# A change to a kernel

A Trainium2 kernel in raw Bass. Each change is traced through the code before it is run; then its result is given, and at the end why.

## The inputs

From the reference program:

~~~python
kernel_name = 'mk_conv_preact_d2_conv_nchw768_32eb48'
~~~

The reference program's inputs, by name, type and shape:

~~~text
x: float32 [2, 768, 64, 64]
L0_conv_in_proj_w: float32 [1536, 768]
L0_conv_conv_w: float32 [1536, 1, 3, 3]
L0_conv_conv_b: float32 [1536]
L0_conv_x_proj_w: float32 [56, 1536]
L0_conv_dt_w: float32 [1, 1536, 48]
L0_conv_dt_b: float32 [1, 1536]
L0_conv_A_log: float32 [1, 1536, 4]
L0_conv_D_param: float32 [1, 1536]
L0_conv_ln_g: float32 [1536]
L0_conv_ln_b: float32 [1536]
L0_conv_out_proj_w: float32 [768, 1536]
L1_conv_W_qkv: float32 [768, 768]
L1_conv_W_out: float32 [768, 768]
L1_conv_temp: float32 [12, 1]
~~~

## The kernel

This version passes the check below. Parts that the changes do not touch are left out, as marked.

~~~python
from contextlib import ExitStack
import concourse.bass as bass
from concourse import mybir
from concourse.alu_op_type import AluOpType as ALU
F32 = mybir.dt.float32
F32R = mybir.dt.float32r
ACT = mybir.ActivationFunctionType
AX = mybir.AxisListType
P = 128
EXPSET = "natural_log_exp_and_others"
SPSET = "softplus"
SILUSET = "silu_and_others"
def wait(eng, sem, value):
    if value > 0:
        eng.wait_ge(sem, value)
def mean_var(vec, v, nc, s, sums, squares, n, own, tmp, shift_scale, shift_bias):
# ... lines 17 to 21 left out
    nc.vector.tensor_scalar(own[:, 0:1], m, 1.0 / n, None, ALU.mult).then_inc(s, 1)
    nc.vector.tensor_scalar(q, q, r, 1.0 / n, ALU.mult, ALU.mult).then_inc(s, 1)
# ... lines 24 to 33 left out
def group_norm_scale(vec, pe, act, nc, s, stats, nstat, tmp, psum, quad, eps, scale, bias):
# ... lines 35 to 37 left out
    def vector_steps(v0, p0, a0):
# ... lines 39 to 57 left out
        nc.vector.tensor_scalar(lg, lg, -0.5, 1.5, ALU.mult, ALU.add).then_inc(v, 1)
# ... lines 59 to 61 left out
        nc.vector.tensor_scalar(bias, mean_g, scale, -1.0, ALU.mult, ALU.mult).then_inc(v, 1)
# ... lines 63 to 74 left out
def build(nc, x, win, wout, xpw, dtw, cw, cols, alog, wqkv, wo2, temp, quad_d, pick_d, sel_d, selb_d,
          ident_d, out):
    B, C, H, W = x.shape
    T = H * W
    ROWS = 8
    N = ROWS * W
    CPB = H // ROWS
    NCH = B * CPB
    XT = C // P
    K = win.shape[0]
    NT = NCH * K
    R = dtw.shape[0]
    NS = 4
    PW = W + 2
    XTR = x.rearrange("b (p t) h w -> b p t (h w)", t=XT)
    OUTR = out.rearrange("b (p t) h w -> b p t (h w)", t=XT)
    x1_d = nc.dram_tensor("x1_scratch", [B, P, XT, T], F32).ap()
    woc_d = nc.dram_tensor("wout_scratch", [XT, P, K, P], F32).ap()
    bc_d = nc.dram_tensor("bc_scratch", [NCH, 2 * NS, N], F32).ap()
    q_d = nc.dram_tensor("q_scratch", [B, XT, CPB, P, N], F32).ap()
    with ExitStack() as keep:
# ... lines 96 to 100 left out
        stats1 = sbk("stats1", [P, CPB * XT, 6])
# ... lines 102 to 104 left out
        shared = dict(B=B, C=C, T=T, N=N, ROWS=ROWS, W=W, CPB=CPB, NCH=NCH, XT=XT, K=K, NT=NT, R=R, NS=NS, PW=PW,
                      XTR=XTR, OUTR=OUTR, x1_d=x1_d, woc_d=woc_d, bc_d=bc_d, q_d=q_d, quad=quad, gsc=gsc, gbi=gbi,
                      stats1=stats1, sum1=sum1, sq1=sq1, gtmp=gtmp, win=win, wout=wout, xpw=xpw, dtw=dtw, cw=cw, cols=cols,
# ... lines 108 to 111 left out
def layer0(nc, g):
    (B, C, T, N, ROWS, W, CPB, NCH, XT, K, NT, R, NS, PW) = (
        g[n] for n in "B C T N ROWS W CPB NCH XT K NT R NS PW".split())
    XTR, x1_d, woc_d, bc_d = g["XTR"], g["x1_d"], g["woc_d"], g["bc_d"]
    quad, gsc, gbi, stats1, gtmp = g["quad"], g["gsc"], g["gbi"], g["stats1"], g["gtmp"]
    sum1, sq1 = g["sum1"], g["sq1"]
    DI = K * P
    with ExitStack() as ctx:
# ... lines 120 to 122 left out
        colt = sb("cols", [P, 5, K])
# ... lines 124 to 126 left out
        bm = sb("b_m", [P, XT])
        pick = sb("pick", [P, 2])
        ident0 = sb("ident0", [P, P])
# ... lines 130 to 133 left out
        convb, dtb, Dp, lng, lnb = (colt[:, n, :] for n in range(5))
        H2 = C // 2
        NB = T // 512
        NW, NO, NV, NX, NG, ND = 2, 2, 3, 2, 3, 5
        NU = 3 * K + 4
        HALF = K // 2
        WV = sb("win_v", [P, NW * XT * P + NV * (ROWS + 2) * PW])
        WR = WV[:, 0:NW * XT * P].rearrange("p (s t q) -> p s t q", s=NW, t=XT)
        OR = sb("wout_ring", [P, NO, HALF, P])
        VS = WV[:, NW * XT * P:].rearrange("p (s r w) -> p s r w", s=NV, r=ROWS + 2)
        HA = sb("halo", [P, K, 2, W])
        UY = sb("uy", [P, NU, N])
        BC = sb("bc", [P, 2 * NS, N])
        BB, CB = BC[:, 0:NS, :], BC[:, NS:2 * NS, :]
        XN = sb("xn", [P, XT, N + W])
        XR = sb("x_res", [P, NX, N])
        G = sb("g_ring", [P, NG, NS, N])
        DL = sb("delta", [P, ND, N])
        DU = sb("du", [P, N])
        SQ = sb("sq", [P, 2, N])
        LS = sb("ln_sums", [P, N])
        CT = sb("conv_part", [P, 2, N])
        RS = sb("ln_rstd", [P, N])
        XD = sb("x_dbl", [P, N])
# ... lines 158 to 162 left out
        p_dt, p_da = ps("p_dt", [P, 2, N]), ps("p_da", [P, 2, N])
# ... lines 164 to 166 left out
        s_win = [sem(f"s_win{n}") for n in range(NW)]
        s_wor = [sem(f"s_wor{n}") for n in range(NO)]
        s_xin, s_bw, s_b, s_c = sem("s_xin"), sem("s_bw"), sem("s_b"), [sem("s_c0"), sem("s_c1")]
        s_gv, s_gp, s_ga, s_st = sem("s_gv1"), sem("s_gp1"), sem("s_ga1"), sem("s_st1")
        s_xs = [sem(f"s_xst{n}") for n in range(4)]
        s_xrl = [sem(f"s_xrl{n}") for n in range(NX)]
        s_xrs = [sem(f"s_xrs{n}") for n in range(NX)]
        (s_xn, s_inp, s_row, s_rowev, s_vev, s_hin, s_hout, s_tap0, s_tap, s_silu, s_xp, s_xd, s_dt,
         s_delta, s_du, s_dbu, s_da, s_scan, s_scp, s_cm, s_skip,
         s_ns2, s_y, s_sq, s_ln, s_ls, s_rsb, s_e2, s_var, s_vare, s_lv, s_rs0, s_nt,
# ... lines 177 to 185 left out
        CL = NCH - 1
        S_PAIR = K * CL + L_SQ
        SLOTS = K * CL + S_LN + 3
        s_wol, s_opl, s_xll, s_xsl = sem("q_wol"), sem("q_opl"), sem("q_xll"), sem("q_xsl")
        s_set = sem("q_set")
# ... lines 191 to 197 stand in the diff
                  (dtt[0:R, :].rearrange("r (j p) -> r j p", p=P), dtw2[0]),
                  (dtt[64:64 + R, :].rearrange("r (j p) -> r j p", p=P), dtw2[1])]
# ... lines 200 to 209 stand in the diff
        def tile(S, lag):
            i = S - lag
            return i if 0 <= i < NT else None
        PAIRS = {0: (0,), 2: (2,), 4: (4, 6), 8: (8, 10)}
        def pairs_at(S):
            c, r = divmod(S - S_SP, K)
# ... lines 216 to 220 left out
        def chunk_at(S, rel):
            c, r = divmod(S - rel, K)
            return c if r == 0 and 0 <= c < NCH else None
        def half_at(S):
            c, e = divmod(S - S_OP, K)
            return (c, *divmod(e, 2)) if 0 <= c < CL else (None, None, None)
        def out_at(S, rel):
# ... lines 228 to 240 stand in the diff
            return i - 2 if i <= 2 * K else i - 1
        norm0_vector, norm0_tensor, norm0_scalar = group_norm_scale(
            nc.vector, nc.tensor, nc.scalar, nc, (s_gv, s_gp, s_ga), stats1[:], CPB * XT, gtmp, p_op, quad[:],
# ... lines 244 to 248 left out
        def zeros(i):
            b, r = divmod(i, CPB * K)
# ... lines 251 to 253 left out
        def cols_of(c):
            k = c % CPB
            lo = 0 if c == 0 else (ROWS * k + 1) * W
            hi = T if k == CPB - 1 else (ROWS * (k + 1) + 1) * W
            return lo, hi
# ... lines 259 to 262 left out
        def ucol(i):
            return UY[:, i % NU, :]
        TAPS = [(dy, dx) for dy in range(3) for dx in range(3) if (dy, dx) not in ((1, 1), (2, 1), (2, 2))]
        def last_bank(m):
            return (p_in[:], p_cv[:], p_dt[:, 0, :], p_dt[:, 1, :], p_op[:], p_ln[:])[m]
        def last_x(m):
            return UY[:, 32 + m, :]
        def norm_bank(c):
            return p_da[:] if c == CL else p_dt[:]
# ... lines 272 to 280 left out
        def load_x(eng, c):
            lo, hi = cols_of(c)
            wait(eng, s_inp, K * c)
            eng.dma_start(XN[:, :, 0:hi - lo], XTR[c // CPB, :, :, lo:hi]).then_inc(s_xin, 16)
            if joint(c):
                eng.dma_start(XN[:, :, N - W:N], XTR[c // CPB + 1, :, :, 0:W]).then_inc(s_xin, 16)
        with nc.Block() as block:
            @block.sync
            def _(sp):
                def load_win(i):
                    if i < NT:
                        wait(sp, s_inp, i - NW + 1)
                        sp.dma_start(WR[:, i % NW], g["win"][i % K]).then_inc(s_win[i % NW], 16)
                def load_wout(e):
                    if e < 2 * XT * CL + 4:
                        wait(sp, s_op, e - NO + 1)
                        m, h = divmod(e % (2 * XT), 2)
                        if e >= 2 * XT * CL:
# ... lines 299 to 334 stand in the diff
                    if r is not None:
                        c, m = divmod(r, XT)
                        b, k = divmod(c, CPB)
# ... lines 338 to 340 left out
                        sp.dma_start(XR[:, r % NX, :], XTR[b, :, m, k * N:(k + 1) * N])\
                          .then_inc(s_xrl[r % NX], 16)
                    r = out_at(S, S_OV + 2)
                    if r is not None:
                        c, m = divmod(r, XT)
                        b, k = divmod(c, CPB)
# ... lines 347 to 351 left out
                    c = chunk_at(S, S_XP[2] + 1)
                    if c is not None:
                        sp.wait_ge(s_xd, c + 1)
# ... lines 355 to 360 stand in the diff
                    c = chunk_at(S, 16)
                    if c is not None:
                        for h in range(2):
# ... lines 364 to 367 left out
                    if S == NT + 2:
# ... lines 369 to 371 left out
                        for m in range(4):
                            dst = WOA[:, m] if m < 2 else WOB[:, m - 2]
                            sp.dma_start(dst, woc_d[m]).then_inc(s_wol, 16)
                    if S == S_PAIR:
                        sp.wait_ge(s_op, 2 * XT * (CL - 1))
                        for m in range(XT):
                            sp.dma_start(last_x(m), XTR[B - 1, :, m, T - N:T]).then_inc(s_xll, 16)
                for e in range(SLOTS - S_OP + 1, 2 * XT * CL + 4):
                    load_wout(e)
                for r in range(XT * CL, XT * NCH):
                    sp.wait_ge(s_ov, r + 1)
                    sp.dma_start(x1_d[B - 1, :, r % XT, T - N:T], last_x(r % XT)).then_inc(s_xsl, 16)
                for n in range(NX):
                    sp.wait_ge(s_xrs[n], 16 * ((XT * CL - n + NX - 1) // NX))
                sp.wait_ge(s_xsl, 16 + 16 * XT)
            @block.tensor
            def _(pe):
                def delta_pair(i, S):
                    pe.wait_ge(s_xd, i // K + 1)
                    wait(pe, s_delta, i)
                    wait(pe, s_rstd, norms_before(S))
                    for h in range(2):
                        jj = (i % K) // 2
                        nc.tensor.matmul(p_dt[:, h, :], dtt[64 * h:64 * h + R, jj * P:(jj + 1) * P],
                                         XD[64 * h:64 * h + R, :], start=True, stop=True).then_inc(s_dt, 1)
                def first_row(i):
                    pe.wait_ge(s_win[i % NW], 16 * (i // NW + 1))
                    wait(pe, s_rowev, i)
                    for t in range(XT):
                        if i == 0:
                            pe.wait_ge(s_xn, t + 1)
                        last = nc.tensor.matmul(p_ln[:, 0:W], WR[:, i % NW, t, :], XN[:, t, 0:W],
                                                start=(t == 0), stop=(t == XT - 1))
                    last.then_inc(s_row, 1)
                def x_proj(c, q, S):
# ... lines 407 to 409 left out
                    for k in range(4 * q, 4 * q + 4):
                        h = k % 2
                        last = nc.tensor.matmul(p_dt[64 * h:64 * h + 64, 0, :], xpt[:, k, :], ucol(c * K + k),
                                                start=(k < 2), stop=(k >= K - 2))
                        if k >= K - 2:
                            last.then_inc(s_xp, 1)
                def in_proj(i, fold_of, pair_of, S):
                    c, j = divmod(i, K)
                    lo, hi = cols_of(c)
                    pe.wait_ge(s_win[i % NW], 16 * (i // NW + 1))
# ... lines 420 to 424 left out
                    n = N if joint(c) else hi - lo - off
                    for t in range(XT):
# ... lines 427 to 434 left out
                        last = nc.tensor.matmul(bank_in(i)[:, 0:n], WR[:, i % NW, t, :], XN[:, t, off:off + n],
                                                start=(t == 0), stop=(t == XT - 1))
                    last.then_inc(s_inp, 1)
                def fold_xproj(c):
                    pe.wait_ge(s_xe, c + 1)
                    nc.tensor.matmul(p_dt[:, 1, :], fold[:], XD[:], start=True, stop=True).then_inc(s_xf, 1)
                def out_proj(c, m, ks):
# ... lines 442 to 447 left out
                    for k in ks:
                        last = nc.tensor.matmul(p_op[:], OR[:, e % NO, k - h * HALF, :], ucol(c * K + k),
                                                start=(k == 0), stop=(k == K - 1))
                    if ks[-1] % HALF == HALF - 1:
                        last.then_inc(s_op, 1)
                def last_products(ms, ks):
                    if ks[0] == 0:
                        pe.wait_ge(s_wol, WST + 16 * 4)
                        if ms[0] == 0:
# ... lines 457 to 463 left out
                    for k in ks:
                        for m in ms:
                            w = WOA[:, m] if m < 2 else WOB[:, m - 2]
                            last = nc.tensor.matmul(last_bank(m), w[:, k, :], ucol(K * CL + k),
                                                    start=(k == 0), stop=(k == K - 1))
                            if k == K - 1:
                                last.then_inc(s_opl, 1)
                def last_out_proj(m):
                    for h in range(2):
                        e = 2 * XT * CL + 2 * (m - 4) + h
                        pe.wait_ge(s_wor[e % NO], 16 * (e // NO + 1))
                        for k in range(h * HALF, (h + 1) * HALF):
# ... lines 476 to 497 stand in the diff
                    if S == S_NORM1 + 1:
                        pe.wait_ge(s_gv, GN_V + 1)
                        nc.tensor.matmul(p_op[:, 0:1], quad[:], gtmp[:, 0:1], start=True, stop=True).then_inc(s_gp, 1)
# ... lines 501 to 512 left out
                    if len(pairs) == 1 and not inside:
                        delta_pair(pairs[0], S)
                    if new is not None and S % K:
# ... lines 516 to 524 stand in the diff
                    i = tile(S, L_SQ)
                    if i is not None and i % 2:
                        c, j = divmod(i, K)
# ... lines 528 to 531 left out
                        for h in range(2):
                            nc.tensor.matmul(p_y[h], ones32[:], ucol(i - 1 + h), start=(j == 1), stop=(j == K - 1))
                            nc.tensor.matmul(p_sq[h], ones32[:], SQ[:, h], start=(j == 1), stop=(j == K - 1))\
# ... lines 535 to 550 left out
                    if c is not None:
# ... lines 552 to 555 left out
                        for tb in range(N // P):
                            last = nc.tensor.matmul(norm_bank(c)[:, 0, 2 * tb:2 * tb + 2], LS[:, tb * P:(tb + 1) * P],
                                                    pick[:], start=True, stop=True)
                        last.then_inc(s_e2, 1)
                    c = chunk_at(S, S_LN + 1)
                    if c is not None:
                        pe.wait_ge(s_nt, 4 * (c + 1))
                        for tb in range(N // P):
                            last = nc.tensor.matmul(norm_bank(c)[:, 1, tb * P:(tb + 1) * P],
                                                    rst[:, tb:tb + 1].broadcast_to([P, P]), ident0[:],
                                                    start=True, stop=True)
                        last.then_inc(s_rsb, 1)
# ... lines 568 to 578 left out
                last_out_proj(4)
                last_out_proj(5)
            @block.scalar
            def _(act):
                nc.scalar.preload_act_table_set(EXPSET)
                act.wait_ge(s_zero, 1)
                act.wait_ge(s_wol, WIN)
                act.wait_ge(s_xll, PAR)
# ... lines 587 to 592 stand in the diff
                def load_norm(c):
                    lo, hi = cols_of(c)
                    b = c // CPB
                    o = XN[:, :, 0:hi - lo]
                    if c < 2:
                        src = o
                        if c == 0:
                            act.wait_ge(s_xin, 16)
                        else:
                            act.wait_ge(s_xsl, 16)
                            act.wait_ge(s_inp, K)
                            src = XRAW[:, 0:XT, 0:hi - lo]
                        for t in range(XT):
                            nc.scalar.activation(o[:, t], src[:, t], ACT.Identity, bias=gbi[:, 0:1], scale=gsc[:, 0:1])\
                              .then_inc(s_xn, 1)
                        return
# ... lines 609 to 615 left out
                def decay(i, n):
# ... lines 617 to 619 left out
                    nc.scalar.activation(p_da[:, n % 2, :], DL[:, i % ND, :], ACT.Exp,
                                         scale=At[:, j * NS + n:j * NS + n + 1]).then_inc(s_da, 1)
                def keep_state(i, p):
                    act.wait_ge(s_cm, NS * i + 2 * p + 2)
                    nc.scalar.activation(ST[:, i % K, 2 * p:2 * p + 2], p_da[:, :, N - 1], ACT.Copy).then_inc(s_scp, 1)
                def product(i, n):
                    wait(act, s_conv, 2 * (i - 1) + n + 1)
                    nc.scalar.activation(rows(CT[:, n]), win_view(i, 2, 1 + n), ACT.Copy,
                                         scale=cwt[:, i % K, 7 + n:8 + n]).then_inc(s_ct, 1)
                def row_out(i):
# ... lines 630 to 632 left out
                    nc.scalar.activation(VS[:, i % NV, 1, 1:1 + W], p_ln[:, 0:W], ACT.Copy).then_inc(s_rowev, 1)
                def silu(q):
                    act.wait_ge(s_conv, 8 * (q + 1))
                    o = UY[:, 4 * q % NU:4 * q % NU + 4, :]
                    nc.scalar.activation(o, o, ACT.Silu).then_inc(s_silu, 1)
                    nc.scalar.preload_act_table_set(EXPSET)
                def x_dbl_sums(c):
                    act.wait_ge(s_xp, 2 * (c + 1))
                    wait(act, s_bw, 16 * c)
                    nc.scalar.activation(XD[:], p_dt[:, 0, :], ACT.Copy).then_inc(s_xe, 1)
                def x_dbl(c):
                    act.wait_ge(s_xf, c + 1)
# ... lines 645 to 650 stand in the diff
                    nc.scalar.activation(DL[:, i % ND, :], p_dt[:, i % 2, :], ACT.Softplus,
                                         bias=dtb[:, i % K:i % K + 1]).then_inc(s_delta, 1)
                def evacuate(i):
                    c, j = divmod(i, K)
# ... lines 655 to 657 left out
                    if c > 0 and k == 0:
                        act.wait_ge(s_hout, houts(i - K))
                        nc.scalar.activation(VS[:, i % NV, 1, 1:1 + W], HA[:, j, 1], ACT.Copy).then_inc(s_hin, 1)
                    if k > 0:
                        act.wait_ge(s_hout, houts(i - K))
                        nc.scalar.activation(VS[:, i % NV, 0:2, 1:1 + W], HA[:, j], ACT.Copy)\
# ... lines 664 to 666 left out
                    nc.scalar.activation(VS[:, i % NV, 2:2 + nr, 1:1 + W], rows(bank_in(i)[:, 0:nr * W]), ACT.Copy)\
                      .then_inc(s_vev, 1)
                    if k < CPB - 1:
                        wait(act, s_hin, hins(i))
                        nc.scalar.activation(HA[:, j], rows(bank_in(i)[:, N - 2 * W:N]), ACT.Copy).then_inc(s_hout, 1)
                    elif c < CL:
                        wait(act, s_hin, hins(i))
                        nc.scalar.activation(HA[:, j, 1], bank_in(i)[:, N - W:N], ACT.Copy).then_inc(s_hout, 1)
                def norm1_shift():
                    own_m, own_v, dev, mean = gtmp[:, 0:1], gtmp[:, 1:2], gtmp[:, 2:3], gtmp[:, 3:4]
                    act.wait_ge(s_gp, GN_P + 1)
                    nc.scalar.activation(mean, p_op[:, 0:1], ACT.Copy).then_inc(s_ga, 1)
# ... lines 679 to 683 left out
                def norm1_scale():
# ... lines 685 to 687 left out
                    nc.scalar.activation(var, p_op[:, 1:2], ACT.Copy, bias=1e-5).then_inc(s_ga, 1)
# ... lines 689 to 695 left out
                    nc.scalar.activation(lg, t, ACT.Copy, scale=var).then_inc(s_ga, 1)
                    act.wait_ge(s_ga, GN_A + 9)
                    nc.scalar.activation(t, lg, ACT.Copy, bias=1.5, scale=-0.5).then_inc(s_ga, 1)
                    act.wait_ge(s_ga, GN_A + 10)
                    nc.scalar.activation(scale, t, ACT.Copy, scale=half).then_inc(s_ga, 1)
                    act.wait_ge(s_ga, GN_A + 11)
                    nc.scalar.activation(t, mean, ACT.Copy, scale=scale).then_inc(s_ga, 1)
                    act.wait_ge(s_ga, GN_A + 12)
                    nc.scalar.activation(bias, t, ACT.Copy, scale=-1.0).then_inc(s_ga, 1)
                for S in range(SLOTS):
# ... lines 706 to 712 left out
                    if c is not None:
                        act.wait_ge(s_rsb, c + 1)
                        wait(act, s_oa, XT * c)
                        nc.scalar.activation(RS[:], norm_bank(c)[:, 1, :], ACT.Copy).then_inc(s_rstd, 1)
# ... lines 717 to 737 left out
                    if i is not None:
                        act.wait_ge(s_y, i + 1)
                        wait(act, s_ln, 2 * (i // 2))
                        nc.scalar.activation(SQ[:, i % 2], ucol(i), ACT.Square).then_inc(s_sq, 1)
# ... lines 742 to 744 left out
                    if i is not None:
                        act.wait_ge(s_du, i + 1)
                        nc.scalar.activation(ucol(i), ucol(i), ACT.Copy, scale=Dp[:, i % K:i % K + 1])\
# ... lines 748 to 761 left out
                    if S % K == 0 and S < NT and S != K:
                        load_norm(S // K)
                    c = chunk_at(S, S_LN + 1)
# ... lines 765 to 771 stand in the diff
                        nc.scalar.preload_act_table_set(SPSET)
                        softplus(pairs[0])
                        softplus(pairs[0] + 1)
# ... lines 775 to 781 left out
                    if r is not None:
                        c, m = divmod(r, XT)
                        bb, k = divmod(c, CPB)
# ... lines 785 to 807 left out
                    if c is not None:
                        act.wait_ge(s_ln, K * (c + 1))
                        nc.scalar.activation(LS[:], p_ln[:], ACT.Copy).then_inc(s_ls, 1)
                    i = tile(S, L_SCAN)
# ... lines 812 to 819 stand in the diff
                        decay(i, 1)
                    if new is not None and S % K == 0:
                        if new == 0:
# ... lines 823 to 831 left out
            def _(pool):
                nc.gpsimd.memset(VS, 0.0).then_inc(s_zero, 1)
                pool.wait_ge(s_zero, 1)
                for S in range(SLOTS):
# ... lines 836 to 848 left out
                    if i is not None:
                        pool.wait_ge(s_delta, i + 1)
                        wait(pool, s_dbu, i)
                        nc.gpsimd.tensor_tensor(DU[:], DL[:, i % ND, :], ucol(i), ALU.mult).then_inc(s_du, 1)
                    if i is not None:
# ... lines 854 to 857 left out
                        nc.gpsimd.tensor_tensor(G[:, i % NG], DU[:].unsqueeze(1).broadcast_to([P, NS, N]),
                                                BB[:], ALU.mult).then_inc(s_dbu, 1)
# ... lines 860 to 874 left out
            def _(vec):
                def scan(i, n):
# ... lines 877 to 883 left out
                    bank = p_da[:, n % 2, :]
                    nc.vector.tensor_tensor_scan(bank, bank, G[:, i % NG, n, :], init, ALU.mult, ALU.add)\
                      .then_inc(s_scan, 1)
                def times_c(i, n):
                    vec.wait_ge(s_scan, NS * i + n + 1)
                    vec.wait_ge(s_c[n // 2], 16 * (i // K + 1))
                    nc.vector.tensor_tensor(G[:, i % NG, n], p_da[:, n % 2, :], CB[:, n], ALU.mult).then_inc(s_cm, 1)
                def tap(i, q):
                    dy, dx = TAPS[q]
                    c, j = divmod(i, K)
# ... lines 894 to 898 left out
                    if q == len(TAPS) - 1:
                        dst = ucol(i)
                        if i == 18:
                            vec.wait_ge(s_wol, WST)
                        if i >= NU:
                            cf, jf = divmod(i - NU, K)
                            vec.wait_ge(s_op, 2 * XT * cf + 2 * XT - (1 if jf < HALF else 0))
                    nc.vector.scalar_tensor_tensor(rows(dst), win_view(i, dy, dx),
                                                   cwt[:, j, 3 * dy + dx:3 * dy + dx + 1],
                                                   rows(p_cv[:]), ALU.mult, ALU.add).then_inc(s_tap, 1)
                def scale_out(r):
                    vec.wait_ge(s_op, 2 * r + 2)
                    vec.wait_ge(s_rstd, r // XT + 1)
                    nc.vector.tensor_tensor(p_op[:], p_op[:], RS[:], ALU.mult).then_inc(s_oa, 1)
                def residual_add(r):
                    m = r % XT
                    vec.wait_ge(s_oa, r + 1)
                    vec.wait_ge(s_xrl[r % NX], 16 * (r // NX + 1))
                    bb, k = divmod(r // XT, CPB)
# ... lines 918 to 934 stand in the diff
                                                       ALU.mult, ALU.subtract).then_inc(s_set, 1)
                nc.vector.memset(xpt[:], 0.0).then_inc(s_set, 1)
                nc.vector.memset(ones32[:], 1.0).then_inc(s_set, 1)
                nc.vector.memset(pick[0:64, 0:1], 0.0).then_inc(s_set, 1)
# ... lines 939 to 963 stand in the diff
                        scan(a, 1)
                        times_c(a, 0)
                        times_c(a, 1)
                    c = chunk_at(S, S_LN + 1)
                    if c is not None:
# ... lines 969 to 971 left out
                        nc.vector.tensor_tensor(tst[:, 1, :], tcol(c, 0), tst[:, 0, :], ALU.mult).then_inc(s_var, 1)
# ... lines 973 to 990 left out
                    if c is not None:
                        vec.wait_ge(s_rs0, c + 1)
                        nc.vector.tensor_tensor(tst[:, 3, :], tcol(c, 4), tst[:, 2, :], ALU.mult).then_inc(s_nt, 1)
                        vec.wait_ge(s_nt, 4 * c + 1)
                        nc.vector.tensor_tensor(tcol(c, 5), tcol(c, 4), tst[:, 3, :], ALU.mult).then_inc(s_nt, 1)
                        vec.wait_ge(s_nt, 4 * c + 2)
                        nc.vector.tensor_scalar(tst[:, 3, :], tcol(c, 5), -0.5, 1.5, ALU.mult, ALU.add)\
                          .then_inc(s_nt, 1)
                        vec.wait_ge(s_nt, 4 * c + 3)
                        nc.vector.tensor_tensor(rst[:], tcol(c, 4), tst[:, 3, :], ALU.mult).then_inc(s_nt, 1)
# ... lines 1001 to 1009 stand in the diff
                        vec.wait_ge(s_opl, PM + 2 * (m // 2) + m % 2 + 1)
                    else:
                        vec.wait_ge(s_op, 2 * XT * CL + 2 * (m - 4) + 2)
                    vec.wait_ge(s_rstd, NCH)
                    nc.vector.tensor_tensor(last_bank(m), last_bank(m), RS[:], ALU.mult).then_inc(s_oa, 1)
                def add_last(r):
# ... lines 1016 to 1018 left out
                    vec.wait_ge(s_xll, PAR + 16 * XT)
                    nc.vector.scalar_tensor_tensor(last_x(m), last_bank(m), bm[:, m:m + 1], last_x(m), ALU.add, ALU.add,
# ... lines 1021 to 1024 left out
def layer1(nc, g):
    (B, C, T, N, CPB, XT) = (g[n] for n in "B C T N CPB XT".split())
# ... lines 1027 to 1029 left out
    NH = 12
    TB = N // P
    NXH, NSQ, NJ, NRX, NXS = 10, 4, 3, 4, 3
    UC = B * CPB
    UNITS = 2 * UC
    with ExitStack() as ctx:
        def sb(name, shape, dtype=F32):
            return ctx.enter_context(nc.sbuf_tensor(name, shape, dtype))
        WX = sb("w_split", [P, XT, XT, 2, P], F32R)
        XH = sb("x_split", [P, NXH, 2, N], F32R)
        WW = sb("w_all", [P, XT, T])
        SQ = sb("w_sq", [P, NSQ, N])
        JK = sb("q_ring", [P, NJ, N])
        RX = sb("x1_ring", [P, NRX, N])
        LT = sb("logits_t", [P, N])
# ... lines 1045 to 1059 left out
        WR = RX[:].rearrange("p s n -> p (s n)")[:, 0:2 * C].rearrange("p (s q o) -> p s q o", s=2, q=XT)
# ... lines 1061 to 1084 left out
        def hi(h):
            return XH[:, h % NXH, 0, :]
        def lo(h):
# ... lines 1088 to 1107 left out
        with nc.Block() as block:
# ... lines 1109 to 1220 left out
            def _(pe):
                def logits(cc, tiles):
                    for t in tiles:
# ... lines 1224 to 1227 left out
                        last = nc.tensor.matmul(p_lt[32 * (t % 4):32 * (t % 4) + 32, :], lsel[:, t, :],
                                                SQ[:, n % NSQ, :], start=(t < 4), stop=(t >= 2),
                                                tile_position=(0, 32 * (t % 4)))
                    last.then_inc(s_lgp, len(tiles) // 2)
                def logits_by_token(cc):
                    pe.wait_ge(s_lt, cc + 1)
                    wait(pe, s_lz, cc)
                    for tb in range(TB):
                        last = nc.tensor.matmul(p_lg[:, tb * NH:(tb + 1) * NH], LT[:, tb * P:(tb + 1) * P], fsel[:],
                                                start=True, stop=True)
                    last.then_inc(s_tl, 1)
                def pi_by_head(cc):
# ... lines 1240 to 1242 left out
                    for tb in range(TB):
                        last = nc.tensor.transpose(p_pt[0:64, tb * P:(tb + 1) * P], pi[:, tb, :], ident[:])
                    last.then_inc(s_tp, 1)
# ... lines 1246 to 1251 left out
                def sum_by_channel(b):
                    pe.wait_ge(s_sh, b + 1)
                    for t in range(XT):
                        last = nc.tensor.matmul(p_sh[:, t:t + 1], f32(selb[0:NH, t * P:(t + 1) * P]),
                                                sh[:, b, CPB:CPB + 1], start=True, stop=True)
                    last.then_inc(s_sp, 1)
# ... lines 1258 to 1314 left out
                def products(u, ms):
                    for q in range(XT):
                        h = XT * u + q
                        for m in ms:
# ... lines 1319 to 1328 left out
                            last = nc.tensor.matmul(bank(m), WX[:, m, q, 1, :], hi(h), start=False,
                                                    stop=(q == XT - 1))
                            if q == XT - 1:
                                last.then_inc(s_acc, 1)
                        if ms[-1] == XT - 1 and q < XT - 1:
                            last.then_inc(s_mm, 1)
# ... lines 1335 to 1347 left out
            def _(act):
                def split_wqkv(m):
                    act.wait_ge(s_wq[m], 16)
                    nc.scalar.activation(WX[:, m, :, 0, :], WRAW[:, :, m * P:(m + 1) * P], ACT.Copy).then_inc(s_wh, 1)
                def split_wo(m):
                    act.wait_ge(s_wor[m % 2], 16 * (m // 2 + 1))
                    act.wait_ge(s_acc, XT * (UC - 1) + m + 1)
                    nc.scalar.activation(WX[:, m, :, 0, :], WR[:, m % 2], ACT.Copy).then_inc(s_oh, 1)
                def prepare(u, q):
# ... lines 1357 to 1365 left out
                    else:
# ... lines 1367 to 1371 left out
                        nc.scalar.activation(hi(h), raw(h), ACT.Copy).then_inc(s_hi, 1)
# ... lines 1373 to 1381 left out
                def square(cc, t):
# ... lines 1383 to 1387 left out
                    nc.scalar.activation(SQ[:, n % NSQ, :], wcol(cc, t), ACT.Square).then_inc(s_w2, 1)
                def logits_out(cc):
                    act.wait_ge(s_lgp, XT // 2 * (cc + 1))
                    wait(act, s_tl, cc)
                    nc.scalar.activation(LT[:], p_lt, ACT.Copy).then_inc(s_lt, 1)
# ... lines 1393 to 1395 left out
                def pi_out(cc):
                    act.wait_ge(s_tp, cc + 1)
                    wait(act, s_pb, XT * cc)
                    nc.scalar.activation(PT[0:64, :], p_pt[0:64, :], ACT.Copy).then_inc(s_pt, 1)
# ... lines 1400 to 1409 left out
                for u in range(UNITS):
# ... lines 1411 to 1413 left out
                    if cc is None:
# ... lines 1415 to 1422 left out
                        if u == 2:
                            act.wait_ge(s_par, 16 * 9)
                            nc.scalar.activation(selb[:], SB0, ACT.Copy).then_inc(s_sel, 1)
# ... lines 1426 to 1696 left out
def kernel(**inputs):
# ... lines 1698 to 1701 left out
    C, DI = 768, 1536
    XT, K = C // P, DI // P
    NH = a["l1_temp"].shape[0]
# ... lines 1705 to 1736 left out
~~~

## The check

Each version is built for the chip and then run in the instruction-level simulator with its race detector on. The run must end, and the outputs must be finite and agree with the reference within bounds. A version can fail by a data race, a semaphore race, a deadlock, NaN or inf, wrong values, a read of memory that it has not written, or a refusal by the build. The simulator fills memory that was never written with NaN and refuses most reads of bytes that still belong to an earlier tile.

## Change 1, to the kernel above

~~~diff
--- before.py
+++ after.py
@@ -191,7 +191,7 @@
         WT = UY[:, 18:36, :].rearrange("p c n -> p (c n)").rearrange("p (k m) -> p k m", k=K)
         WSTORE = woc_d.rearrange("m p k q -> p k m q")
         XRAW = G[:].rearrange("p g s n -> p (g s) n")
-        swap, lngd = XD[:, 0:P], XD[:, P:P + K]
+        swap, lncol = XD[:, 0:P], XD[:, P:P + 2 * K].rearrange("p (s k) -> p s k", s=2)
         dtw2 = g["dtw"].rearrange("r (j two p) -> two r j p", two=2, p=P)
         params = [(At[:], g["alog"]), (cwt[:], g["cw"]), (quad[:], g["quad_d"]), (fold[:], g["ident_d"]), (ident0[:], g["ident_d"]),
                   (swap[0:64, :], g["ident_d"][64:P, :]), (swap[64:P, :], g["ident_d"][0:64, :]),
@@ -200,10 +200,8 @@
         PAR = 16 * (len(params) + 1)
         WIN = 32
         WST = WIN + 16 * K
-        SET_X, SET_C, SET_L, SET_F, SET_B = 1, 6, 7, 8, 9
-        S_CEN = 4
-        PM, BM = 2, 3
-        S_BM = (1, 2, 3)
+        SET_X, SET_L, SET_F, SET_B = 1, 8, 9, 10
+        PM = 2
         NX0 = 2 * (XT - 1)
         WOA = XN[:].rearrange("p t n -> p (t n)")[:, 0:2 * K * P].rearrange("p (m k q) -> p m k q", m=2, k=K)
         WOB = WV[:, 0:2 * K * P].rearrange("p (m k q) -> p m k q", m=2, k=K)
@@ -228,13 +226,16 @@
             r, odd = divmod(S - rel, 2)
             return r if not odd and 0 <= r < XT * CL else None
         NPIECE = CPB * XT
+        NBH = NB // 2
+        AHEAD = 19
+        LOADED = {16: 0, 17: 0, 18: 1, 19: 1, 20: 2, 21: 3, 22: 3, 23: 5}
         S_NORM1 = NPIECE // 2 + 1
         def stage(n):
-            return UY[:, NU - 4 + n % 4, :]
-        def stage0(t):
-            return (UY[:, 0:8, :], UY[:, 8:16, :], XRAW[:, 0:8, :], BC[:])[t % 4]
-        def xs_count(n):
-            return n // 4 + 1 + (2 if n % 4 < XT - 4 else 1)
+            if n < 2 * XT:
+                n = n if n < 9 else n - 9
+                return (UY[:, 4 * n:4 * n + 4, :] if n < 4 else XRAW[:, 4 * n - 16:4 * n - 12, :] if n < 7 else
+                        BC[:, 4 * n - 28:4 * n - 24, :])
+            return (DL[:, 0:4, :], BC[:, 0:4, :], BC[:, 4:8, :], UY[:, 12:16, :])[n % 4]
         def bank_in(i):
             return p_op if i < 2 * K and i % 2 else p_in
         def same_bank(i):
@@ -299,36 +300,45 @@
                             m += XT - 2
                         sp.dma_start(OR[:, e % NO], woc_d[m, :, h * HALF:(h + 1) * HALF, :])\
                           .then_inc(s_wor[e % NO], 16)
+                def load_stage(n):
+                    b, r = divmod(n, 2 * XT)
+                    t, h = divmod(r, 2)
+                    if n >= 4:
+                        sp.wait_ge(s_st, NBH * (n - 3))
+                    sp.dma_start(stage(n).rearrange("p c n -> p (c n)"), XTR[b, :, t, h * (T // 2):(h + 1) * (T // 2)])\
+                      .then_inc(s_xs[n % 4], 16)
                 sp.dma_start(colt[:], g["cols"]).then_inc(s_wol, 16)
+                for n in range(4):
+                    load_stage(n)
                 sp.dma_start(WT, g["wout"]).then_inc(s_wol, 16)
-                sp.dma_start(stage0(0).rearrange("p c n -> p (c n)"), XTR[0, :, 0, :]).then_inc(s_xs[0], 16)
                 for dst, src in params:
                     sp.dma_start(dst, src).then_inc(s_xll, 16)
                 sp.wait_ge(s_set, SET_X)
                 sp.dma_start(xpt[:, :, 0:R + 2 * NS], g["xpw"]).then_inc(s_xll, 16)
-                for t in range(1, XT):
-                    wait(sp, s_st, NB * (t - 3))
-                    sp.dma_start(stage0(t).rearrange("p c n -> p (c n)"), XTR[0, :, t, :]).then_inc(s_xs[t % 4], 16)
+                for n in range(4, 2 * XT):
+                    load_stage(n)
                 load_x(sp, 0)
-                for i in range(NW - 1):
+                for i in range(NW):
                     load_win(i)
-                lo, hi = cols_of(1)
-                sp.wait_ge(s_st, 3 * NB)
-                sp.dma_start(XRAW[:, 0:XT, 0:hi - lo], XTR[0, :, :, lo:hi]).then_inc(s_xsl, 16)
+                for n in range(2 * XT, 2 * XT + 4):
+                    load_stage(n)
                 for S in range(SLOTS):
-                    load_win(S + NW - 1)
-                    if 0 <= S - S_CEN - 1 < K:
-                        k = S - S_CEN - 1
-                        sp.wait_ge(s_set, SET_B + 2 * (k + 1))
-                        sp.dma_start(WSTORE[:, k], WT[:, k, :].rearrange("p (m q) -> p m q", q=P)).then_inc(s_wol, 16)
+                    if S > 0:
+                        load_win(S + NW - 1)
+                    for n in range(2 * XT + 4, 4 * XT):
+                        if S == LOADED[n]:
+                            load_stage(n)
+                    if S == 2:
+                        lo, hi = cols_of(1)
+                        sp.wait_ge(s_st, 7 * NBH)
+                        sp.dma_start(XRAW[:, 0:XT, 0:hi - lo], XTR[0, :, :, lo:hi]).then_inc(s_xsl, 16)
+                    for k in range(K):
+                        if S == max(k - 2, 2):
+                            sp.wait_ge(s_set, SET_B + 2 * (k + 1))
+                            sp.dma_start(WSTORE[:, k], WT[:, k, :].rearrange("p (m q) -> p m q", q=P)).then_inc(s_wol, 16)
                     if S == S_OP - 1:
                         sp.wait_ge(s_wol, WST)
                         load_wout(0)
-                    for n in (2 * S, 2 * S + 1):
-                        if n < NPIECE:
-                            t, k = divmod(n, CPB)
-                            sp.wait_ge(s_st, NPIECE + max(n - 3, 0))
-                            sp.dma_start(stage(n), XTR[1, :, t, k * N:(k + 1) * N]).then_inc(s_xs[n % 4], 16)
                     if S >= S_OP:
                         load_wout(S - S_OP + 1)
                     r = out_at(S, S_OV - 1)
@@ -355,6 +365,8 @@
                         sp.dma_start(bc_d[c], XD[R:R + 2 * NS, :]).then_inc(s_bw, 16)
                         sp.wait_ge(s_bw, 16 * (c + 1))
                         wait(sp, s_dbu, K * c)
+                        if c == 0:
+                            sp.wait_ge(s_st, 2 * NPIECE)
                         sp.dma_start(BB[:].rearrange("p n t -> p (n t)"),
                                      bc_d[c, 0:NS].rearrange("n t -> (n t)").partition_broadcast(P))\
                           .then_inc(s_b, 16)
@@ -476,22 +488,23 @@
                             last = nc.tensor.matmul(last_bank(m), OR[:, e % NO, k - h * HALF, :], ucol(K * CL + k),
                                                     start=(k == 0), stop=(k == K - 1))
                         last.then_inc(s_op, 1)
-                def bias_products(ms):
-                    for m in ms:
-                        for k in range(K):
-                            last = nc.tensor.matmul(p_dt[:, 1, m:m + 1], WT[:, k, m * P:(m + 1) * P], lnb[:, k:k + 1],
-                                                    start=(k == 0), stop=(k == K - 1))
-                        if m == XT - 1:
-                            last.then_inc(s_opl, 1)
                 pe.wait_ge(s_wol, WIN)
                 pe.wait_ge(s_set, SET_L)
+                for k in range(K):
+                    for h in range(2):
+                        last = nc.tensor.matmul(p_da[0:2, h, 0:H2], lncol[:, :, k], WT[:, k, h * H2:(h + 1) * H2],
+                                                start=(k == 0), stop=(k == K - 1))
+                last.then_inc(s_opl, 1)
+                pe.wait_ge(s_lv, 3)
+                pe.wait_ge(s_xll, PAR)
                 for h in range(2):
-                    for k in range(K):
-                        last = nc.tensor.matmul(p_da[:, h, 0:H2], lngd[:, k:k + 1].broadcast_to([P, P]),
-                                                WT[:, k, h * H2:(h + 1) * H2], start=(k == 0), stop=(k == K - 1))
-                    last.then_inc(s_opl, 1)
-                bias_products(range(XT - len(S_BM)))
-                pe.wait_ge(s_xll, PAR)
+                    nc.tensor.matmul(p_da[:, h, 0:H2], ident0[0:2, 0:1].broadcast_to([2, P]), SQ[0:2, h, 0:H2],
+                                     start=True, stop=True)
+                for m in range(XT):
+                    h, o = divmod(m * P, H2)
+                    last = nc.tensor.matmul(p_dt[:, 1, m:m + 1], SQ[0:2, h, o:o + P], ident0[0:2, 1:2],
+                                            start=True, stop=True)
+                last.then_inc(s_opl, 1)
                 norm0_tensor(0, 0, 0)
                 pe.wait_ge(s_set, SET_F)
                 for S in range(SLOTS):
@@ -516,9 +529,6 @@
                         in_proj(new, to_fold, pairs[0] if inside else None, S)
                     if len(pairs) > 1:
                         delta_pair(pairs[0], S)
-                    if S in S_BM:
-                        m = XT - len(S_BM) + S_BM.index(S)
-                        bias_products((m,))
                     c, m, h = half_at(S)
                     if c is not None and S % K == 0:
                         out_proj(c, m, range(h * HALF, (h + 1) * HALF))
@@ -587,6 +597,8 @@
                 nc.scalar.activation(At[:], At[:], ACT.Exp).then_inc(s_lv, 1)
                 act.wait_ge(s_lv, 1)
                 nc.scalar.mul(At[:], At[:], -1.0).then_inc(s_lv, 1)
+                act.wait_ge(s_opl, 1)
+                nc.scalar.activation(SQ[0:2, :, 0:H2], p_da[0:2, :, 0:H2], ACT.Copy).then_inc(s_lv, 1)
                 act.wait_ge(s_lv, 2)
                 norm0_scalar(0, 0, 0)
                 act.wait_ge(s_gv, GN_V)
@@ -645,6 +657,8 @@
                     nc.scalar.activation(XD[:], p_dt[:, 1, :], ACT.Copy).then_inc(s_xd, 1)
                 def softplus(i):
                     act.wait_ge(s_dt, i + 1)
+                    if i == 0:
+                        act.wait_ge(s_st, 2 * NPIECE)
                     if i >= ND:
                         act.wait_ge(s_du, i - ND + 1)
                         act.wait_ge(s_da, NS * (i - ND + 1))
@@ -765,7 +779,7 @@
                     if c is not None:
                         act.wait_ge(s_vare, c + 1)
                         nc.scalar.activation(tcol(c, 4), tst[:, 2, :], ACT.Ln).then_inc(s_lv, 1)
-                        act.wait_ge(s_lv, c + 3)
+                        act.wait_ge(s_lv, c + 4)
                         nc.scalar.activation(tcol(c, 4), tcol(c, 4), ACT.Exp, scale=-0.5).then_inc(s_rs0, 1)
                     pairs = pairs_at(S)
                     if len(pairs) == 1 and S % 4 == 1:
@@ -812,8 +826,6 @@
                     if i is not None:
                         keep_state(i, 1)
                     i = tile(S, L_CH)
-                    if i == 0:
-                        act.wait_ge(s_set, SET_B + 2 * K)
                     if i is not None:
                         wait(act, s_scp, 2 * i)
                         decay(i, 0)
@@ -918,17 +930,13 @@
                     nc.vector.scalar_tensor_tensor(XR[:, r % NX, :], p_op[:], bm[:, m:m + 1], XR[:, r % NX, :],
                                                    ALU.add, ALU.add,
                                                    accum_out=sum1[:, bb, m * CPB + k:m * CPB + k + 1]).then_inc(s_ov, 1)
-                def statistics(S):
-                    for n in (2 * S - 2, 2 * S - 1):
-                        if 0 <= n < NPIECE:
-                            vec.wait_ge(s_xs[n % 4], 16 * xs_count(n))
-                            nc.vector.bn_stats(stats1[:, n, :], stage(n)).then_inc(s_st, 1)
+                def statistics(n, qs):
+                    vec.wait_ge(s_xs[n % 4], 16 * (n // 4 + 1))
+                    for q in qs:
+                        nc.vector.bn_stats(stats1[:, NBH * (n % (2 * XT)) + q, :], stage(n)[:, q, :]).then_inc(s_st, 1)
                 def centre(k):
-                    if not 0 <= k < K:
+                    if k >= K:
                         return
-                    if k == 0:
-                        vec.wait_ge(s_opl, BM)
-                        nc.vector.tensor_copy(bm[:], p_dt[:, 1, 0:XT]).then_inc(s_set, 1)
                     for h in range(2):
                         o = WT[:, k, h * H2:(h + 1) * H2]
                         nc.vector.scalar_tensor_tensor(o, o, lng[:, k:k + 1], p_da[:, h, 0:H2],
@@ -939,25 +947,32 @@
                 nc.vector.memset(pick[0:64, 1:2], 1.0 / (32 * DI)).then_inc(s_set, 1)
                 nc.vector.memset(pick[64:P, 0:1], 1.0 / (32 * DI)).then_inc(s_set, 1)
                 nc.vector.memset(pick[64:P, 1:2], 0.0).then_inc(s_set, 1)
-                vec.wait_ge(s_wol, WIN)
-                nc.vector.tensor_scalar(lngd, lng, 1.0 / DI, None, ALU.mult).then_inc(s_set, 1)
-                for t in range(XT):
-                    vec.wait_ge(s_xs[t % 4], 16 * (t // 4 + 1))
-                    for q in range(NB):
-                        nc.vector.bn_stats(stats1[:, t * NB + q, :], stage0(t)[:, q, :]).then_inc(s_st, 1)
-                    if t == XT - 2:
+                vec.wait_ge(s_wol, 16)
+                nc.vector.tensor_scalar(lncol[:, 0, :], lng, 1.0 / DI, None, ALU.mult).then_inc(s_set, 1)
+                nc.vector.tensor_copy(lncol[:, 1, :], lnb).then_inc(s_set, 1)
+                for n in range(2 * XT):
+                    statistics(n, range(NBH))
+                    if n == 2 * XT - 3:
                         vec.wait_ge(s_xll, PAR)
                         nc.vector.tensor_add(fold[:], fold[:], swap).then_inc(s_set, 1)
                 vec.wait_ge(s_st, NPIECE)
                 norm0_vector(0, 0, 0)
+                vec.wait_ge(s_opl, PM)
+                nc.vector.tensor_copy(bm[:], p_dt[:, 1, 0:XT]).then_inc(s_set, 1)
+                centre(0)
+                centre(1)
+                for n in range(2 * XT, AHEAD):
+                    statistics(n, range(NBH))
+                    if n < 2 * XT + 3:
+                        centre(n - 2 * XT + 2)
                 for S in range(SLOTS):
-                    if S < K:
-                        statistics(S)
+                    if 2 <= S < 12:
+                        r = NBH * (AHEAD - 2 * XT) + 2 * (S - 2)
+                        statistics(2 * XT + r // NBH, range(r % NBH, r % NBH + 2))
+                        centre(S + 3)
                     if S == S_NORM1:
                         vec.wait_ge(s_st, 2 * NPIECE)
                         nc.vector.bn_aggr(gtmp[:, 0:2], stats1[:].rearrange("p n s -> p (n s)")).then_inc(s_gv, 1)
-                    if S < K:
-                        centre(S - S_CEN)
                     a, b, r = tile(S, L_SCAN), tile(S, L_CONV), out_at(S, S_OV)
                     if a is not None:
                         scan(a, 0)
@@ -1001,9 +1016,6 @@
                     if b is not None:
                         for n in range(3, len(TAPS)):
                             tap(b, n)
-                    if S >= K:
-                        statistics(S)
-                        centre(S - S_CEN)
                 def scale_last(r):
                     m = r % XT
                     if m < 4:
~~~

### Trace

1. Hunks, in order.
- `lngd` becomes `lncol`, two planes of K columns in XD[:, P:P+2K].
- SET_* are renumbered; S_CEN, BM and S_BM go.
- `stage(n)` now names half-tiles over UY, XRAW, BC and DL; NBH, AHEAD and LOADED are new.
- SP: four stage loads are issued between the `colt` load and the WT load; `load_stage`, LOADED, the XRAW load and the WSTORE stores are rescheduled; the c == 0 BB load gains a wait.
- PE: the set-up products use p_da[0:2], SQ and ident0, with the bias into p_dt[:, 1]; `bias_products` goes.
- ACT: p_da is copied to SQ; `softplus` gains a wait on s_st; the Ln wait becomes c + 4; the SET_B wait before `decay` goes.
- VectorE: `statistics` and `centre` are rescheduled; `wait_ge(s_wol, WIN)` becomes `wait_ge(s_wol, 16)`.

2. Sizes. C = 768 gives XT = 6, and K = 12. The old `stage0` held T in 8 slots of N, so CPB = 8, T = 8N, and bn_stats over 512 pieces gives N = 512, NB = 8, NBH = 4, NPIECE = 48, H2 = 384. A stage is [P, 4, 512], half of T, which matches `h * (T // 2)`.

3. s_set count. memset xpt is 1, ones32 2, the four pick memsets 3 to 6, the two lncol writes 7 and 8 (SET_L), fold 9 (SET_F), bm 10 (SET_B), and each centre adds 2. Store k waits 10 + 2(k+1), which is exactly centre(k). SET_X = 1 still means the xpt memset.

4. Stage buffers for batch 0. n = 0..3 use UY[0:16], 4..6 XRAW[0:12], 7 and 8 BC, 9..11 UY[0:12]. Load 9 waits s_st >= 24, so stages 0 to 5 have been read. Load 4 waits s_st >= 4, after s_xs[0] has been consumed at 16, so each s_xs[n % 4] has one DMA in flight. `16 * (n // 4 + 1)` agrees.

5. Batch 1. n = 12 is DL, 13 BC[0:4], 14 BC[4:8], 15 UY[12:16], then round again. Load 13 waits 40 and stage 7 ended at 32; load 14 waits 44 and stage 8 ended at 36. VectorE takes 12..18 before its loop. At S = 2, r = 28 gives n = 19, q 0..1; at S = 6, r = 36 gives n = 21; at S = 11, r = 46 gives n = 23, q 2..3. Total 96. Does stage 23 in UY[12:16] collide with ucol(12)? VectorE itself writes ucol(12) in a tap at S >= 12, behind that read.

6. Deadlock. VectorE before its loop needs load 18, at SP's S = 1, behind `load_win(2)`, which needs s_inp >= 1. That is PE's first projection, fed by norm 0, which VectorE has already finished. Load 23 at SP's S = 5 waits s_st >= 80, met at VectorE's S = 3. SP at S = 2 stores k = 0..4; centre(2..4) run before the loop with n = 12..14. Store 5 at S = 3 needs centre(5), at VectorE's S = 2, whose stage 19 was loaded at S = 1. Store 11 at S = 9 needs centre(11), at S = 8. No cycle appears.

7. Set-up products. The first group leaves row 0 = the mean of lng·W and row 1 = lnb·W in p_da[0:2], one bank per h. s_opl reaches 1 on the last matmul, and matmuls complete in order. ACT copies both banks to SQ and raises s_lv from 2 to 3; PE waits 3. Column 0 of ident0[0:2] is (1, 0), so the broadcast picks row 0; column 1 picks row 1. `divmod(m * P, H2)` gives h = 0 for m = 0..2 and h = 1 for 3..5. s_opl reaches PM = 2. Values match the old formula. Ln number c makes s_lv 3 + c + 1, so c + 4 is right.

8. Later users of those banks and buffers. Does `decay` overwrite p_da before the centres have read it, with its wait gone? `softplus(0)` on the same ACT queue waits s_st >= 96, whose last increment is at VectorE's S = 11, behind centre(11). That closes it, and protects DL. BB's load also waits 96. p_dt[:, 1] is read into bm before any tap, and the fold that rewrites it follows silu, which follows the convolutions. XRAW is refilled after s_st >= 28, which includes stages 4 to 6. The CB load lines are left out.

9. `scale_last` waits PM + m + 1, and set-up now leaves s_opl at 2, so the m-th last product brings exactly that count.

10. The changed wait on s_wol. Writers: `sp.dma_start(colt[:], g["cols"]).then_inc(s_wol, 16)`, then four `load_stage`, then `sp.dma_start(WT, g["wout"]).then_inc(s_wol, 16)`. For n < 4 `load_stage` has no wait, so SP issues WT without waiting for colt. Reader: `vec.wait_ge(s_wol, 16)`, then `tensor_scalar(lncol[:, 0, :], lng, ...)`, where lng is a view of colt. Is 16 proof that colt has landed? Both DMAs are in flight on one semaphore, and WT can supply all or part of the 16. The Trainium skill's DMA page says completion is not FIFO per issuing engine and warns that two in-flight DMAs sharing a semaphore can pass a wait early. The four loads in between do not order the two.

11. Is there another order between colt and this read? VectorE's earlier instructions are memsets of xpt, ones32 and pick; none waits on colt. The first s_xs wait comes later, in `statistics(0)`, behind this read. The old wait of 32 needed both DMAs whole; 16 is an intermediate value of the shared total. PE and ACT still wait WIN = 32, and `tap` waits WST, both totals over everything issued so far. So only the VectorE wait is open. If it passes early, lng and lnb are read while colt may be unwritten.

12. Weighing. Stage slots, counts, banks and waits close in the printed lines. The one open place is `vec.wait_ge(s_wol, 16)`, which either the `colt` or the WT increment can meet. It stands at the start of layer 0, on every schedule. In a plain run colt, small and first, would probably land in time and the values would be right, so the detector is what should object. The forecast is a semaphore race on s_wol; the remaining doubt is whether the detector treats DMAs of one queue as ordered.

Verdict before the run: it fails with a semaphore race (chance of passing: 27 in 100).

### Result

The version failed with a semaphore race.

~~~text
SemaphoreRace: DVE (I-20129) waits for semaphore $167 q_wol >= 16, which can be met by SP (I-52) (incremented it to 16) and also by SP (I-57) (incremented it to 32): on hardware the wait may pass after either.
~~~

## Trying a fix

Step 10 found it: DVE's wait (I-20129) for q_wol >= 16 can be met by SP's `colt` load (I-52) or its `WT` load (I-57). The `WT` increment must follow `colt`'s; waiting on SP before `WT` keeps every total and the early `lncol` writes.

~~~diff
--- before.py
+++ after.py
@@ -311,4 +311,5 @@
                 for n in range(4):
                     load_stage(n)
+                sp.wait_ge(s_wol, 16)
                 sp.dma_start(WT, g["wout"]).then_inc(s_wol, 16)
                 for dst, src in params:
~~~

When SP passes its new wait, only `colt` has been issued on s_wol, so 16 means that it has landed whole. `WT` then adds to the count only after that, and the VectorE wait of 16 proves `colt`. No total changes, and the wait needs no compute engine, so no cycle arises. The remaining risk is a second fault that this one hid, such as the left-out CB load refilling `BC` while stage 22 is still read. Chance of passing: 84 in 100.

The patched version passed the check.

The pass confirms that SP's wait before WT closes the race, and with it the remaining hunks on the simulated schedule; the patched version was not run on a chip. It cures the fault. It gives up the overlap of colt with WT and with the parameter loads queued behind. "The `WT` increment must follow `colt`'s" is too strong: a semaphore of its own for colt would also serve.

## Why change 1 failed

The Trainium skill's DMA page decides the case: completion is not FIFO per issuing engine, so a partial total of a semaphore shared by two DMAs in flight names neither of them. Before the change, the readers at set-up waited for `WIN`, 32, the sum of both increments, which needs both loads whole. By the same page the failing version could, on a chip, read colt before it landed (not run).

The trace in hindsight. The forecast was right; steps 10 and 11 decided it, and both hold. Recounted and holding: 19 × 4 = 76 pieces before the loop, 80 after VectorE's S = 3, 96 after S = 11, and `SET_B` = 10. The result settles the doubt of step 12 for these two loads: the detector does not treat the increments of `colt` and `WT`, two DMAs of one SP queue, as ordered. Step 5's `S >= 12` rests on the left-out lag. Step 8 leaves the CB load open; the patched version passed with that load unchanged. "Would probably land in time" in step 12 is a guess about timing.

To carry over. When a wait on a semaphore shared by several DMAs counts only some of their increments, check that each other increment is ordered after the wait or after the increments that it counts; issue order on one queue does not show it.
